# Two-layer graph network: neighbour sums, then edge-filtered messages, with layer norms

A Trainium2 kernel in raw Bass, and a series of changes to it. Each change is traced through the code, then its result is given.

After a set-up block, the next block walks 403 tiles of 1024 edges: GpSimd gathers source rows by indirect DMA, the tensor engine sums them with one-hot matmuls into windows of 42 nodes in `bank[0]`, and the vector engine adds each window into `aggT`. The same loop computes the hidden edge features `hid`, which the sync engine stores tile by tile in `hid_d`, and plans the tables `sorted_d`, parts of which it zeroes from `zero`. `layer0_nodes` then makes the layer-0 node outputs. `layer1_edges` reloads `hid`, forms the filtered messages, scatters them into `sorted_d` and sums them in blocks of 512 rows, and `layer1_nodes` finishes the output. Engines run their own programs and are ordered by explicit semaphores, many of them primed so that the first trip needs no special case.

## The inputs

The reference program's inputs, by name, type and shape:

~~~text
x: float32 [12500, 128]
src: int32 [412500]
dst: int32 [412500]
edge_attr_50: float32 [412500, 50]
edge_weight: float32 [412500]
L0_gnn_W1: float32 [128, 128]
L0_gnn_b1: float32 [128]
L0_gnn_W2: float32 [128, 128]
L0_gnn_b2: float32 [128]
L1_gnn_lin1_w: float32 [128, 128]
L1_gnn_nn_w1: float32 [128, 50]
L1_gnn_nn_b1: float32 [128]
L1_gnn_nn_w2: float32 [128, 128]
L1_gnn_nn_b2: float32 [128]
L1_gnn_lin2_w: float32 [128, 128]
L1_gnn_lin2_b: float32 [128]
~~~

## The kernel

This version passes the check below. Parts that the changes do not touch are left out, as marked.

~~~python
from contextlib import ExitStack
import concourse.bass as bass
from concourse import mybir
D = 128
P = 128
N = 12500
E = 412500
GAUSS = 50
UNIT = 512
G = UNIT // P
UNITS = -(-N // UNIT)
NPAD = UNITS * UNIT
SUB = 8
HALF = SUB // 2
HE = HALF * P
TE = SUB * P
T = -(-E // TE)
EPAD = T * TE
NGRP = -(-T // P)
WIN = 42
KEEP = 3 * WIN
MAXJOBS = T * (-(-N // WIN))
LN_EPS = 1e-5
CREDIT = 4
CUTOFF = 10.0
PI = 3.141592653589793
MAGIC = 1.5 * 2.0 ** 23
NB = NPAD // P
RW = 132
BLOCK = 512
PARTS = 4
PT = -(-T // PARTS)
PART_COLS = PT * SUB
TURN = 3
SLOTS = TURN * PT
PART_ROWS = SLOTS * BLOCK
TABLES = 2
TABLE_PARTS = PARTS // TABLES
TABLE_TILES = TABLE_PARTS * PT
TABROWS = TABLE_PARTS * PART_ROWS
BEHIND = 4
SUMMING = T - PT - BEHIND
PAIRS = NB + SUB
PLAN_STEPS = 9
assert SUMMING % 2 == 0 and TABLE_TILES % 2 == 0
assert PT * TE // BLOCK + NB < SLOTS and NB < PT
def edge_network_kernel(nc, x_rows, x_cols, src_cols, dst_cols, w_cols, dst_rows,
                        attr_cols, W1, b1, W2, b2, lin1T, nn1T, nn2T, nnb2, lin2T, lin2b, out):
    f32, i32, i16, bf16 = mybir.dt.float32, mybir.dt.int32, mybir.dt.int16, mybir.dt.bfloat16
    ALU = mybir.AluOpType
    ACT = mybir.ActivationFunctionType
    AX = mybir.AxisListType
    ds = bass.ds
    ctx = ExitStack()
    with ctx:
        def sb(name, shape, dt):
            return ctx.enter_context(nc.sbuf_tensor(name, shape, dt))
        def sem(name):
            return ctx.enter_context(nc.semaphore(name))
        dst16 = nc.dram_tensor("dst16", [T, TE], i16, kind="Internal").ap()
        base_d = nc.dram_tensor("base_d", [NGRP * P, 1], i32, kind="Internal").ap()
        nwin_d = nc.dram_tensor("nwin_d", [NGRP * P, 1], i32, kind="Internal").ap()
        hid_d = nc.dram_tensor("hidden", [T + 1, P, 2, HE], f32, kind="Internal").ap()
        x1_d = nc.dram_tensor("x1_d", [NPAD, D], f32, kind="Internal").ap()
        h1_parts = nc.dram_tensor("h1_parts", [NPAD, 3 * D], bf16, kind="Internal").ap()
        spare = nc.dram_tensor("spare", [32, 16], f32, kind="Internal").ap()
        sorted_d = [nc.dram_tensor(f"sorted_messages{k}", [TABROWS + TE, RW], f32, kind="Internal").ap() for k in range(TABLES)]
        srci = sb("srci", [P, T * SUB], i32)
        dstf = sb("dstf", [P, T * SUB], f32)
        wgt = sb("wgt", [P, T * SUB], f32)
        rank = sb("rank", [P, T * SUB], f32)
        meta = sb("meta", [P, T * SUB, 2], f32)
# ... lines 73 to 84 left out
        slot_rows = sb("slot_rows", [P, SLOTS], f32)
        earlier = sb("earlier", [P, SUB, SUB], f32)
        cols = sb("cols", [P, P], f32)
        pidx = sb("pidx", [P, 1], f32)
        spare_rows = sb("spare_rows", [P, SUB], f32)
        half_pi = sb("half_pi", [P, 1], f32)
        eps = sb("eps", [P, 1], f32)
        ones3 = sb("ones3", [P, P], bf16)
        bias3 = {n: sb(f"bias3_{n}", [P, HE], bf16) for n in ("b2", "nnb2", "lin2b")}
        zero = sb("zero", [P, 8 * RW], f32)
        zero16 = sb("zero16", [P, P], bf16)
        ends = sb("ends", [P, PARTS * PT], i32)
        tail = sb("tail", [P, 1], i32)
        slot_node = sb("slot_node", [P, PARTS * SLOTS + TURN], i32)
        slot_row = sb("slot_row", [P, PARTS * SLOTS + TURN], i32)
        w_sb = {n: sb(f"w_{n}", [P, D], f32) for n in ("W1", "W2", "lin1T", "nn2T", "lin2T")}
        nn1 = sb("nn1", [P, D], f32)
        b1c = sb("b1c", [P, 1], f32)
        bank = [ctx.enter_context(nc.psum_tensor(f"bank{i}", [P, 512], f32)) for i in range(8)]
# ... lines 104 to 107 left out
        with ExitStack() as c0:
            def sb0(name, shape, dt):
                return c0.enter_context(nc.sbuf_tensor(name, shape, dt))
# ... lines 111 to 128 left out
            COLS = T * SUB
# ... lines 130 to 134 left out
            with nc.Block() as block:
                @block.sync
                def _(sp):
                    for i in range(NGRP):
                        sp.dma_start(rows_i[0:g[i], i, :], dst_rows[P * i:P * i + g[i], :]).then_inc(dst_in[i], 16)
                    sp.dma_start(wgt[:, :], w_cols).then_inc(w_in, 16)
                    sp.wait_ge(s_win, 1)
                    sp.dma_start(base_d[:, :].rearrange("(i p) o -> p i o", p=P), least[:, :].rearrange("p (i o) -> p i o", o=1), allow_slow_non_contiguous=True).then_inc(win_st, 16)
                    sp.dma_start(nwin_d[:, :].rearrange("(i p) o -> p i o", p=P), most[:, :].rearrange("p (i o) -> p i o", o=1), allow_slow_non_contiguous=True).then_inc(win_st, 16)
                    sp.wait_ge(win_st, 32)
                    sp.dma_start(base[:, 0:T], base_d[0:T, :].rearrange("t o -> o t").broadcast_to([P, T])).then_inc(s_tab, 16)
                    sp.dma_start(nwin[:, 0:T], nwin_d[0:T, :].rearrange("t o -> o t").broadcast_to([P, T])).then_inc(s_tab, 16)
                    for i in range(NGRP):
                        sp.wait_ge(dst_half, i + 1)
                        sp.dma_start(dst16[P * i:P * i + g[i], :], rows_h[0:g[i], i, :]).then_inc(s_st, 16)
                    sp.wait_ge(s_st, 16 * NGRP)
                    sp.wait_ge(s_tab, 32)
# ... lines 152 to 177 left out
                def _(pool):
                    pool.memset(nn1[:, :], 0.0).then_inc(padded, 1)
                    pool.memset(ones3[:, :], 0.0).then_inc(padded, 1)
                    for n in ("b2", "nnb2", "lin2b"):
                        pool.memset(bias3[n][:, :], 0.0).then_inc(padded, 1)
                    pool.memset(zero[:, :], 0.0).then_inc(s_pool, 1)
                    pool.memset(half_pi[:, :], PI / 2).then_inc(s_pool, 1)
                    pool.wait_ge(s_pool, 1)
# ... lines 186 to 193 left out
                    pool.wait_ge(padded, 5)
                    pool.memset(ones3[0:3, :], 1.0).then_inc(s_pool, 1)
                    pool.memset(upto[:, :], 1.0).then_inc(s_pool, 1)
                    pool.memset(ones[:, :], 1.0).then_inc(s_pool, 1)
# ... lines 198 to 200 left out
                    pool.iota(cols[:, :], pattern=[[1, P]], base=0, channel_multiplier=0,
                              allow_small_or_imprecise_dtypes=True).then_inc(s_pool, 1)
                    pool.iota(slot_rows[:, :], pattern=[[BLOCK, SLOTS]], base=0, channel_multiplier=0,
                              allow_small_or_imprecise_dtypes=True).then_inc(s_pool, 1)
                    pool.iota(pidx[:, :], pattern=[[0, 1]], base=0, channel_multiplier=1,
                              allow_small_or_imprecise_dtypes=True).then_inc(s_pool, 1)
                    pool.iota(spare_rows[:, :], pattern=[[P, SUB]], base=TABROWS, channel_multiplier=1,
                              allow_small_or_imprecise_dtypes=True).then_inc(s_pool, 1)
                    pool.wait_ge(s_pool, 18)
                    pool.affine_select(out=ident[:, :], in_=ident[:, :], compare_op=ALU.not_equal, fill=1.0,
# ... lines 211 to 220 left out
                    for i, n in enumerate(("b2", "nnb2", "lin2b")):
                        for k in range(3):
                            pool.dma_start(bias3[n][k:k + 1, :], bpart[0:1, k, i, :, :].rearrange("o a d -> o (a d)")).then_inc(s_b3, 16)
                    pool.wait_ge(s_b3, 16 * 9)
                    for s in range(SUB):
                        pool.wait_ge(gathered[s], 16)
                @block.vector
                def _(dve):
# ... lines 229 to 243 left out
                    dve.tensor_copy(bpart[:, :, :, 1:4, :].rearrange("o k i a d -> o (k i) a d"),
                                    bpart[:, :, :, 0:1, :].rearrange("o k i a d -> o (k i) a d")
                                    .broadcast_to([1, 9, 3, D])).then_inc(s_split, 1)
                    for i in range(NGRP):
                        dve.wait_ge(dst_in[i], 16)
# ... lines 249 to 280 left out
        with ExitStack() as c1:
            def sb1(name, shape, dt):
                return c1.enter_context(nc.sbuf_tensor(name, shape, dt))
            with ExitStack() as c2:
                def sb2(name, shape, dt):
                    return c2.enter_context(nc.sbuf_tensor(name, shape, dt))
# ... lines 287 to 310 left out
                bucket_counts, plan, planned, ends_ready, tail_steps = (
                    sem(n) for n in ("bucket_counts", "plan", "planned", "ends_ready", "tail_steps"))
                attr_padded, attr_in = sem("attr_padded"), sem("attr_in")
                z1_set, abs1, exp1, ln1, hid_set = (sem(n) for n in ("z1_set", "abs1", "exp1", "ln1", "hid_set"))
                hid_st = sem("hid_stored")
                blocks_cleared = sem("blocks_cleared")
                parts = [(q, q * PT, min((q + 1) * PT, T)) for q in range(PARTS)]
                def made(k, h):
                    return 2 * k + h + 1
                def taken_up(k, h):
                    return 2 * k + h + 3
                with nc.Block() as block:
                    @block.sync
                    def _(sp):
                        sp.dma_start(aggT[:, 0:NPAD], x_cols).then_inc(x_loaded, 16)
                        for n, v in (("W1", W1), ("W2", W2), ("lin1T", lin1T), ("nn2T", nn2T), ("lin2T", lin2T)):
                            sp.dma_start(w_sb[n][:, :], v).then_inc(weights_in, 16)
                        sp.dma_start(b1c[:, :], b1).then_inc(weights_in, 16)
                        def store_hidden(t):
                            wait_apart(sp, hid_set, taken_up(t, 1), passed_sp)
                            sp.dma_start(hid_d[ds(t, 1), :, :, :].rearrange("o p h e -> p (o h e)"), hid[:, :, :].rearrange("p h e -> p (h e)")).then_inc(hid_st, 16)
                        prime(sp, spare[16:17, :], hid_st, zero)
                        sp.wait_ge(attr_padded, 1)
                        end = sp.alloc_register("sp0_end")
                        for k in range(TABLES):
                            with sp.Fori(k * TABLE_TILES, min((k + 1) * TABLE_TILES, T)) as t:
                                wait_apart(sp, z1_set, made(t, 1), passed_sp)
                                sp.dma_start(attr[0:GAUSS + 1, :, :].rearrange("a h e -> a (h e)"), attr_cols[:, ds(t * TE, TE)]).then_inc(attr_in, 16)
                                store_hidden(t)
                                wait_apart(sp, ends_ready, t + 1, passed_sp)
                                sp.reg_load(end, ends[0:1, ds(t, 1)])
                                row = sp.snap(end, min_val=0, max_val=TABROWS - BLOCK)
                                sp.dma_start(sorted_d[k][ds(row, BLOCK), :].rearrange("(p g) d -> p (g d)", p=P // 2), zero[0:P // 2, :]).then_inc(blocks_cleared, 16)
                        store_hidden(T)
                        for q in range(PARTS):
                            sp.reg_load(end, ends[0:1, q * PT + NB:q * PT + NB + 1])
                            row = sp.snap(end, min_val=0, max_val=TABROWS - BLOCK)
                            sp.dma_start(sorted_d[q // TABLE_PARTS][ds(row, 2 * BLOCK), :].rearrange("(p g) d -> p (g d)", p=P),
                                         zero[:, :]).then_inc(blocks_cleared, 16)
                        sp.wait_ge(hid_st, 16 * (T + 2))
                        sp.wait_ge(blocks_cleared, 16 * (T + PARTS))
                        sp.wait_ge(weights_in, 16 * 6)
                        sp.wait_ge(x_loaded, 16)
                    @block.scalar
                    def _(act):
                        def soft_1(t, h):
                            act.wait_ge(z1_set, made(t, h))
                            act.wait_ge(hid_set, made(t, h))
# ... lines 359 to 381 left out
                    def _(pool):
                        jobs = TileTable(pool, "pool0", nwin)
                        with pool.Fori(0, T) as t:
                            windows = jobs.windows()
                            with pool.Fori(0, windows):
                                j = jobs.number()
                                for s in range(SUB):
                                    if s == HALF + 1:
                                        jobs.read_ahead(t)
                                    if s % HALF == 0:
                                        pool.wait_ge(gidx_ready[s // HALF], j + 1)
                                    wait_apart(pool, summed, SUB * j + s + 1, passed)
                                    pool.indirect_dma_start(
                                        xg[s][:, :], None, x_rows,
                                        bass.IndirectOffsetOnAxis(ap=gidx[s // HALF][:, s % HALF:s % HALF + 1], axis=0),
                                    ).then_inc(gathered[s], 16)
                                jobs.step()
                    @block.tensor
                    def _(pe):
                        def plan_part(q):
                            pe.wait_ge(bucket_counts, NB + q * PT)
                            nc.tensor.matmul(bank[5][0:NB, 0:1], counts[:, 0:NB], ones[:, 0:1], start=True, stop=True).then_inc(planned, 1)
                            pe.wait_ge(plan, PLAN_STEPS * q + 3)
                            nc.tensor.matmul(bank[5][:, 128:128 + NB], blocks[0:NB, :], before_col[0:NB, :], start=True, stop=True)
                            nc.tensor.matmul(bank[5][:, 256:256 + NB], blocks[0:NB, :], upto[0:NB, :], start=True, stop=True)
                            nc.tensor.matmul(bank[5][0:NB, 384:385], upto[0:NB, :], blocks[0:NB, 0:1], start=True, stop=True).then_inc(planned, 1)
                            pe.wait_ge(plan, PLAN_STEPS * q + 5)
                            nc.tensor.matmul(bank[4][:, 0:SLOTS], ones16[0:NB, :], at_or_past[0:NB, :], start=True, stop=True).then_inc(planned, 1)
                        nc.tensor.matmul(bank[0][:, 0:WIN], lower[:, :], zero16[:, 0:WIN], start=True, stop=True).then_inc(summed, SUB)
                        for h in range(2):
                            nc.tensor.matmul(bank[2 + h][:, :], ident[:, :], zero[:, 0:HE], start=True, stop=True).then_inc(z1_set, 1)
                        pe.sem_inc(counted, 1)
                        jobs = TileTable(pe, "pe0", nwin)
                        for q, first, past_last in parts:
                            plan_part(q)
                            with pe.Fori(first, past_last) as t:
# ... lines 418 to 422 left out
                                for s in range(SUB):
                                    ins = nc.tensor.matmul(in_tile, ones16[:, :], oha[:, s, :], start=(s == 0), stop=(s == SUB - 1))
                                ins.then_inc(counted, 1)
                                with pe.Fori(0, windows):
                                    j = jobs.number()
                                    pe.wait_ge(flushed, j + 2)
                                    pe.wait_ge(onehot_ready, j + 1)
                                    for s in range(SUB):
                                        if s == HALF:
                                            jobs.read_ahead(t)
                                        pe.wait_ge(gathered[s], 16 * (j + 2))
                                        nc.tensor.matmul(bank[0][:, 0:WIN], xg[s][:, :], onehot[:, s, :],
                                                         start=(s == 0), stop=(s == SUB - 1)).then_inc(summed, 1)
                                    jobs.step()
                                for h in range(2):
                                    pe.wait_ge(attr_in, 16 * (t + 1))
                                    pe.wait_ge(hid_set, taken_up(t, h))
                                    nc.tensor.matmul(bank[2 + h][:, :], nn1[:, :], attr[:, h, :], start=True, stop=True).then_inc(z1_set, 1)
                    @block.vector
                    def _(dve):
                        dve.sem_inc(rank_set, 1)
                        dve.sem_inc(seen_set, 1)
                        dve.sem_inc(hid_set, 2)
                        dve.sem_inc(bucket_counts, NB)
                        dve.memset(attr[:, :, :], 0.0).then_inc(attr_padded, 1)
                        def wide(ap, n):
                            return ap.rearrange("p (s o) -> p s o", o=1).broadcast_to([P, SUB, n])
                        def tall(ap, n):
                            return ap.rearrange("p (o w) -> p o w", o=1).broadcast_to([P, SUB, n])
                        def add_window(node, job):
                            dve.wait_ge(flushed, job)
                            dve.tensor_tensor(aggT[:, ds(node, WIN)], aggT[:, ds(node, WIN)], bank[0][:, 0:WIN],
                                              ALU.add).then_inc(flushed, 1)
                        def hidden(t, h):
                            dve.wait_ge(ln1, made(t, h))
                            dve.wait_ge(hid_st, 16 * (t + 1))
                            dve.scalar_tensor_tensor(hid[:, h, :], bank[2 + h][:, :], 0.0, soft1[h][:, :], ALU.max, ALU.add).then_inc(hid_set, 1)
                        def plan_part(q):
                            base_row = q % TABLE_PARTS * PART_ROWS
                            dve.wait_ge(planned, 3 * q + 1)
                            dve.tensor_copy(cnt_i[0:NB, :], bank[5][0:NB, 0:1]).then_inc(plan, 1)
                            dve.wait_ge(plan, PLAN_STEPS * q + 1)
                            dve.tensor_single_scalar(blocks_i[0:NB, :], cnt_i[0:NB, :], 9, ALU.arith_shift_right).then_inc(plan, 1)
                            dve.wait_ge(plan, PLAN_STEPS * q + 2)
                            dve.tensor_single_scalar(blocks[0:NB, :], blocks_i[0:NB, 0:1].broadcast_to([NB, P]), 1.0, ALU.add).then_inc(plan, 1)
                            dve.wait_ge(planned, 3 * q + 2)
                            dve.tensor_single_scalar(next_row[0:NB, :], bank[5][0:NB, 384:385], float(BLOCK), ALU.mult).then_inc(plan, 1)
                            dve.wait_ge(plan, PLAN_STEPS * q + 4)
                            dve.tensor_single_scalar(at_or_past[0:NB, :], slot_rows[0:NB, :], next_row[0:NB, 0:1], ALU.is_ge).then_inc(plan, 1)
                            dve.wait_ge(seen_set, q * PT + 1)
                            dve.wait_ge(ahead_set, q * PT)
                            dve.tensor_scalar(seen[:, :], bank[5][:, 128:128 + NB], float(BLOCK), float(base_row), ALU.mult, ALU.add).then_inc(plan, 1)
                            dve.tensor_scalar(ends[:, q * PT:q * PT + NB], bank[5][:, 256:256 + NB], float(BLOCK), float(base_row - BLOCK),
                                              ALU.mult, ALU.add).then_inc(plan, 1)
                            dve.wait_ge(plan, PLAN_STEPS * q + 7)
                            dve.tensor_scalar(ends[:, q * PT + NB:(q + 1) * PT], bank[5][:, 256 + NB - 1:256 + NB], float(BLOCK), float(base_row),
                                              ALU.mult, ALU.add).then_inc(ends_ready, PT)
                            dve.wait_ge(planned, 3 * q + 3)
                            at = slice(q * SLOTS, (q + 1) * SLOTS)
                            dve.tensor_single_scalar(slot_node[:, at], bank[4][:, 0:SLOTS], float(P), ALU.mult)
                            dve.scalar_tensor_tensor(used[:, :], bank[4][:, 0:SLOTS], NB - 0.5, slot_rows[:, :], ALU.is_lt, ALU.mult).then_inc(plan, 1)
                            dve.wait_ge(plan, PLAN_STEPS * q + 8)
                            dve.tensor_single_scalar(slot_row[:, at], used[:, :], float(base_row), ALU.add).then_inc(plan, 1)
                            dve.wait_ge(plan, PLAN_STEPS * (q + 1))
                        dve.tensor_copy(fixed_cols, cols[:, 0:NB]).then_inc(fixed_set, 1)
                        dve.tensor_copy(fixed_earlier, earlier[:, :, :]).then_inc(fixed_set, 1)
                        dve.wait_ge(fixed_set, 2)
                        dve.sem_inc(flushed, 1)
                        jobs = TileTable(dve, "dve0", nwin, base)
                        last = dve.alloc_register("dve0_last_node")
                        dve.reg_mov(last, 0)
                        for q, first, past_last in parts:
                            plan_part(q)
                            with dve.Fori(first, past_last) as t:
                                here = dve.snap(t * SUB, min_val=0, max_val=(T - 1) * SUB)
                                dve.tensor_single_scalar(rel[:, :], dstf[:, ds(here, SUB)], basef[:, ds(t, 1)], ALU.subtract).then_inc(rel_set, 1)
                                dve.wait_ge(rank_set, t + 1)
                                dve.wait_ge(counted, t + 1)
                                dve.tensor_tensor(oha[:, :, :], tall(fixed_cols, NB), wide(bucket16[:, ds(here, SUB)], NB),
                                                  ALU.is_equal).then_inc(oha_set, 1)
                                windows = jobs.windows()
                                with dve.Fori(0, windows):
                                    j = jobs.number()
                                    node = jobs.first_node()
                                    before = dve.snap(last, min_val=0, max_val=NPAD - WIN)
                                    dve.wait_ge(rel_set, t + j + 1)
                                    dve.wait_ge(summed, SUB * (j + 1))
# ... lines 510 to 520 left out
                                dve.tensor_tensor(pair[:, :, :], wide(bucket16[:, ds(here, SUB)], SUB), tall(bucket16[:, ds(here, SUB)], SUB),
                                                  ALU.is_equal).then_inc(pair_set, 1)
                                dve.wait_ge(counted, t + 2)
                                dve.wait_ge(seen_set, t + 1)
                                dve.tensor_tensor(ahead, above, seen[:, :], ALU.add).then_inc(ahead_set, 1)
# ... lines 526 to 550 left out
                        dve.tensor_single_scalar(tail[:, :], turns_f[:, 1:2], MAGIC, ALU.subtract)
            layer0_nodes(nc, sem, sb1, aggT, x_rows, x1_d, h1_parts, w_sb, b1c, bias3, ones3, ident, eps, zero, spare, bank, landed)
        with ExitStack() as c4:
            layer1_edges(nc, sem, lambda n, s, d: c4.enter_context(nc.sbuf_tensor(n, s, d)), dst16, hid_d,
                         h1_parts, sorted_d, dstf, rank, meta, cols, basef, base, nwin, pidx, spare_rows,
                         ones3, landed, bias3, w_sb["nn2T"], bank, aggT, slot_node, slot_row, tail)
        with ExitStack() as c6:
            layer1_nodes(nc, sem, lambda n, s, d: c6.enter_context(nc.sbuf_tensor(n, s, d)), x1_d, aggT, w_sb["lin2T"],
                         bias3, ones3, ident, eps, zero, spare, bank, out)
def done(c, h):
    return 2 * c + h + CREDIT + 1
def freed(c, h):
    return 2 * c + h + CREDIT - 1
class TileTable:
    def __init__(self, engine, name, nwin, base=None):
        self.engine, self.nwin, self.base = engine, nwin, base
        self.job, self.count, self.next_count, self.node, self.next_node = (
            engine.alloc_register(f"{name}_{r}") for r in ("job", "count", "next_count", "node", "next_node"))
        engine.reg_mov(self.job, 0)
        engine.reg_load(self.next_count, nwin[0:1, 0:1])
        if base is not None:
            engine.reg_load(self.next_node, base[0:1, 0:1])
    def windows(self):
        self.engine.reg_mov(self.count, self.next_count)
        if self.base is not None:
            self.engine.reg_mov(self.node, self.next_node)
        return self.engine.snap(self.count, min_val=1, max_val=-(-N // WIN))
    def number(self):
        return self.engine.snap(self.job, min_val=0, max_val=MAXJOBS)
    def first_node(self):
        return self.engine.snap(self.node, min_val=0, max_val=NPAD - WIN)
# ... lines 582 to 590 left out
    def __init__(self, engine, name):
        self.engine = engine
        self.sent = [engine.alloc_register(f"{name}_sent{b}") for b in range(2)]
        for b in range(2):
            engine.reg_mov(self.sent[b], 0)
    def number(self, b):
        return self.engine.snap(self.sent[b], min_val=0, max_val=MAXJOBS)
    def step(self, b):
        self.engine.reg_add(self.sent[b], self.sent[b], 1)
# ... lines 600 to 610 left out
def count_bucket(dve, counts, bucket16, cols, hits, q, b):
    first, past_last = q * PART_COLS, min((q + 1) * PART_COLS, T * SUB)
    return dve.tensor_scalar(hits[:, 0:past_last - first], bucket16[:, first:past_last], cols[:, bass.ds(b, 1)], 0.0,
                             mybir.AluOpType.is_equal, mybir.AluOpType.add, accum_out=counts[:, bass.ds(b, 1)])
def prime(engine, spare, semaphore, zero):
    engine.dma_start(spare, zero[0:1, 0:16]).then_inc(semaphore, 16)
def wait_apart(engine, semaphore, value, passed):
    engine.wait_ge(semaphore, value)
    engine.sem_inc(passed, 1)
LN_STEPS = 2 + 3 * G
def ln_step(c, h, k):
    return LN_STEPS * (2 * c + h + 2) + k
def rows_done(c, h):
    return G * (2 * c + h + 3)
def rows_freed(c, h):
    return G * (2 * c + h + 1)
Y_SET, VAR_SET, LN_DONE = 1, 1 + 2 * G, LN_STEPS
# ... lines 628 to 664 left out
def unit_nodes(c, h):
    return bass.ds(c * 2 * UNIT + h * UNIT, UNIT)
def unit_rows(dram, c, h):
    return dram[unit_nodes(c, h), :].rearrange("(p g) d -> p g d", g=G)
def layer0_nodes(nc, sem, sbuf, aggT, x_rows, x1_d, h1_parts, w_sb, b1c, bias3, ones3, ident, eps, zero, spare, bank, landed):
    f32, bf16, i32 = mybir.dt.float32, mybir.dt.bfloat16, mybir.dt.int32
    ALU, ACT = mybir.AluOpType, mybir.ActivationFunctionType
# ... lines 672 to 684 left out
    with nc.Block() as block:
# ... lines 686 to 707 left out
        def _(pe):
            def first(c, h):
                k = h % 2
                pe.wait_ge(hid, freed(c, h))
                nc.tensor.matmul(bank[k][:, :], w_sb["W1"][:, :], aggT[:, unit_nodes(c, h)], start=True, stop=True).then_inc(up, 1)
            def second(c, h):
                k = h % 2
                pe.wait_ge(steps, ln_step(c, h - 2, Y_SET))
                nc.tensor.matmul(bank[2 + k][:, :], ones3[:, :], bias3["b2"][:, :], start=True, stop=False)
                pe.wait_ge(hid, done(c, h))
                for g in range(G):
                    ins = nc.tensor.matmul(bank[2 + k][:, g * P:g * P + P], hidT[k][:, g, :], w_sb["W2"][:, :],
# ... lines 720 to 728 left out
            def linear(c, h):
# ... lines 730 to 735 left out
                ins.then_inc(lin, 1)
                nc.tensor.matmul(bank[4 + k][:, :], w_sb["lin1T"][:, :], x1T[k][:, :], start=True, stop=True).then_inc(h1T_made, 1)
            for s in (up, down, turned, lin, h1T_made):
                pe.sem_inc(s, CREDIT)
            in_turn(pe, (3, first), (2, second), (1, turn), (1, linear))
        @block.scalar
        def _(act):
            def relu(c, h):
# ... lines 744 to 746 left out
                nc.scalar.activation(hidT[k][:, :, :], bank[k][:, :].rearrange("f (p g) -> f g p", g=G), ACT.Relu,
                                     bias=b1c[:, 0:1]).then_inc(hid, 1)
            def root(c, h):
                k = h % 2
# ... lines 751 to 777 left out
        def _(pool):
            for b in range(2):
                for h in range(2):
                    for k in range(HALF):
                        prime(pool, spare[16 + 8 * b + 4 * h + k:17 + 8 * b + 4 * h + k, :], landed[b][h], zero)
            for b in range(2):
                for h in range(2):
                    pool.wait_ge(landed[b][h], 16 * HALF)
# ... lines 786 to 814 left out
def layer1_edges(nc, sem, sbuf, dst16, hid_d, h1_parts, sorted_d, dstf, rank, meta, cols, basef, base, nwin,
# ... lines 816 to 843 left out
    def tail_pairs(engine):
        return engine.value_load(tail[0:1, 0:1], min_val=1, max_val=most_pairs)
# ... lines 846 to 849 left out
    with nc.Block() as block:
        @block.sync
        def _(sp):
# ... lines 853 to 855 left out
            begun = [[sp.alloc_register(f"sp1_begun{b}_{k}") for k in range(4)] for b in range(2)]
            def load_hidden(t):
                for b in range(2):
                    sp.reg_mov(begun[b][3], begun[b][2])
                    sp.reg_mov(begun[b][2], begun[b][1])
                    sp.reg_mov(begun[b][1], begun[b][0])
                    sp.reg_mov(begun[b][0], sent.sent[b])
                j = jobs.number()
                wait_apart(sp, z2_set, freed(j, 1), passed_sp)
                sp.dma_start(hid[:, :, :].rearrange("p h e -> p (h e)"), hid_d[ds(t + 1, 1), :, :, :].rearrange("o p h e -> p (o h e)")).then_inc(hid_in, 16)
            def load_windows(t, b):
                windows = jobs.windows()
                with sp.Fori(0, windows):
                    j = jobs.number()
                    node = jobs.first_node()
                    wait_apart(sp, oh_set, j + 1, passed_sp)
                    sp.dma_start(dstb[:, :], dst16[ds(t, 1), :].broadcast_to([P, TE])).then_inc(dstb_in, 16)
                    wait_apart(sp, taken, freed(j, 1), passed_sp)
                    sp.dma_start(h1w[0:KEEP, :], h1_parts[ds(node, WIN), :].rearrange("r (k d) -> k r d", k=3)).then_inc(h1w_in, 16)
                    jobs.read_ahead(t)
                    jobs.step()
                    sent.step(b)
            def find_blocks(c, k):
                sp.reg_load(at, slot_row[0:1, ds(first_slot(c, k), 1)])
            def written():
                for b in range(2):
                    for h in range(2):
                        wait_apart(sp, landed[b][h], room(sp.snap(begun[b][3], min_val=0, max_val=MAXJOBS)), passed_sp)
            def load_blocks(c, k, table, used=True):
                row = sp.snap(at, min_val=0, max_val=TABROWS - TURN * BLOCK)
                if used:
                    wait_apart(sp, summed1, first_slot(c, k), passed_sp)
                sp.dma_start(block_rows[k][:, :, :, :].rearrange("p u g d -> p u (g d)"),
                             table[ds(row, TURN * BLOCK), :].rearrange("(u p g) d -> p u (g d)", u=TURN, p=P)).then_inc(block_in[k], 16)
            def tile_beside_sums(c, k, table):
                t = c * 2 + (alone + k)
# ... lines 892 to 920 left out
        def _(pe):
            jobs = TileTable(pe, "pe1", nwin)
            def second_layer(t, j, h):
                pe.wait_ge(filt_set, freed(j, h))
                nc.tensor.matmul(bank[2 + h][:, :], ones3[:, :], bias3["nnb2"][:, :], start=True, stop=False)
                pe.wait_ge(hid_in, 16 * (t + 1))
                for s in range(HALF):
                    ins = nc.tensor.matmul(bank[2 + h][:, s * P:s * P + P], hid[:, h, s * P:s * P + P], nn2T[:, :],
# ... lines 929 to 938 left out
            def windows_of(t):
                windows = jobs.windows()
                with pe.Fori(0, windows):
                    j = jobs.number()
                    second_layer(t, j, 0)
                    second_layer(t, j, 1)
                    jobs.read_ahead(t)
                    take_h1(j, 0)
                    take_h1(j, 1)
                    jobs.step()
            def sum_turn(c, k):
                for u in range(TURN):
                    pe.wait_ge(added, first_slot(c, k) + u + 1)
                    pe.wait_ge(hot_set, first_slot(c, k) + u + 1)
                    for s in range(HALF):
                        ins = nc.tensor.matmul(sums[u][:, 0:P], block_rows[k][:, u, s, 0:D], hot[u][:, s, :],
                                               start=(s == 0), stop=(s == HALF - 1))
                    ins.then_inc(summed1, 1)
            for s in (z2_set, taken):
                pe.sem_inc(s, CREDIT)
            pe.sem_inc(summed1, TURN)
            with pe.Fori(0, alone) as t:
                windows_of(t)
            with pe.Fori(0, pairs) as c:
                for k in range(2):
                    windows_of(c * 2 + (alone + k))
                    sum_turn(c, k)
            with pe.Fori(0, tail_pairs(pe)) as c:
                for k in range(2):
                    sum_turn(c + pairs, k)
        @block.scalar
        def _(act):
            jobs = TileTable(act, "act1", nwin)
            sent = RowTable(act, "act1")
            def softplus_2(j, h):
                act.wait_ge(z2_set, done(j, h))
                act.wait_ge(filt_set, freed(j, h))
# ... lines 976 to 983 left out
            def windows_of(t, b):
                windows = jobs.windows()
                here = act.snap(t * SUB, min_val=0, max_val=(T - 1) * SUB)
                with act.Fori(0, windows):
                    j = jobs.number()
                    softplus_2(j, 0)
                    put_meta(b, 0, here)
                    jobs.read_ahead(t)
                    softplus_2(j, 1)
                    put_meta(b, 1, here)
                    jobs.step()
                    sent.step(b)
# ... lines 996 to 1016 left out
            def windows_of(t, b, table):
                windows = jobs.windows()
                with pool.Fori(0, windows):
                    j = jobs.number()
                    scatter(j, b, 0, table)
                    jobs.read_ahead(t)
                    scatter(j, b, 1, table)
                    jobs.step()
                    sent.step(b)
# ... lines 1026 to 1031 left out
        def _(dve):
# ... lines 1033 to 1061 left out
            def windows_of(t, b):
                windows = jobs.windows()
                j0 = jobs.number()
                here = dve.snap(t * SUB, min_val=0, max_val=(T - 1) * SUB)
                dve.wait_ge(rel_set, t + j0 + 1)
                dve.tensor_single_scalar(lowest[:, :], basef[:, ds(t, 1)], (WIN - 1) / 2, ALU.add)
                dve.tensor_tensor(rel0[:, :], pidx[:, :], basef[:, ds(t, 1)], ALU.add).then_inc(rel_set, 1)
                with dve.Fori(0, windows):
                    j = jobs.number()
                    dve.wait_ge(rel_set, t + j + 2)
                    one_hot(j)
                    find_rows(j, here)
                    jobs.read_ahead(t)
                    message(j, b, 0, here)
                    message(j, b, 1, here)
                    dve.tensor_single_scalar(lowest[:, :], lowest[:, :], float(WIN), ALU.add)
                    dve.tensor_single_scalar(rel0[:, :], rel0[:, :], float(WIN), ALU.add).then_inc(rel_set, 1)
                    jobs.step()
                    sent.step(b)
            def hot_block(c, k, u):
# ... lines 1082 to 1084 left out
                dve.tensor_tensor(hot[u][:, :, :], cols[:, :].rearrange("p (o n) -> p o n", o=1).broadcast_to([P, HALF, P]),
                                  block_rows[k][:, u, :, D:D + 1].broadcast_to([P, HALF, P]), ALU.is_equal).then_inc(hot_set, 1)
            def add_turn(c, k):
                for u in range(TURN):
# ... lines 1089 to 1114 left out
def layer1_nodes(nc, sem, sbuf, x1_d, aggT, lin2T, bias3, ones3, ident, eps, zero, spare, bank, out):
    f32 = mybir.dt.float32
    ALU, ACT = mybir.AluOpType, mybir.ActivationFunctionType
# ... lines 1118 to 1129 left out
        def _(sp):
            def load_x1(c, h):
                k = h % 2
                sp.wait_ge(steps, ln_step(c, h - 2, Y_SET))
                sp.dma_start(x1[k][:, :, :], node_rows(x1_d, c, h)).then_inc(x1_in[k], 16)
            in_turn(sp, (1, load_x1))
        @block.tensor
        def _(pe):
            def linear(u):
                k = u % 2
                pe.wait_ge(steps, ln_step(0, u - 2, Y_SET))
                nc.tensor.matmul(bank[2 + k][:, :], ones3[:, :], bias3["lin2b"][:, :], start=True, stop=False)
                for g in range(G):
                    at = u * UNIT + g * P
                    ins = nc.tensor.matmul(bank[2 + k][:, g * P:g * P + P], aggT[:, at:at + P], lin2T[:, :],
                                           start=False, stop=(g == G - 1))
                ins.then_inc(lin, 1)
            pe.sem_inc(lin, CREDIT)
            for u in range(UNITS):
                linear(u)
        @block.scalar
        def _(act):
            def root(c, h):
                k = h % 2
                act.wait_ge(steps, ln_step(c, h, VAR_SET))
                nc.scalar.activation(std[k][:, :], mean_var[k][:, :, 1], ACT.Sqrt, bias=eps[:, 0:1]).then_inc(std_set, 1)
            def norm(c, h):
                k = h % 2
                act.wait_ge(steps, ln_step(c, h, LN_DONE))
                wait_apart(act, stored[k], 16 * (c + h // 2 + 1), passed_act)
                for g in range(G):
                    nc.scalar.activation(o[k][:, g, :], y[k][:, g, :], ACT.Identity,
                                         bias=shift[k][:, g:g + 1], scale=rstd[k][:, g:g + 1]).then_inc(o_set, 1)
            act.sem_inc(std_set, CREDIT)
            act.sem_inc(o_set, 2 * G)
            in_turn(act, (0, root), (0, norm))
        @block.gpsimd
        def _(pool):
            def store(c, h):
                k = h % 2
                pool.wait_ge(o_set, rows_done(c, h))
                pool.dma_start(node_rows(out, c, h), o[k][:, :, :]).then_inc(stored[k], 16)
            for k in range(2):
                prime(pool, spare[24 + k:25 + k, :], stored[k], zero)
            in_turn(pool, (0, store))
            for k in range(2):
                pool.wait_ge(stored[k], 16 * (1 + (UNITS + 1 - k) // 2))
        @block.vector
        def _(dve):
            def residual(c, h):
                k = h % 2
                dve.wait_ge(o_set, rows_freed(c, h))
                dve.wait_ge(lin, done(c, h))
                dve.wait_ge(x1_in[k], 16 * (c + h // 2 + 1))
                dve.tensor_tensor(y[k][:, :, :], bank[2 + k][:, :].rearrange("p (g d) -> p g d", g=G),
                                  x1[k][:, :, :], ALU.add).then_inc(steps, 1)
                layer_norm_stats(dve, steps, passed, c, h, y[k], stats[k], mean_var[k])
            def factors(c, h):
                k = h % 2
                dve.wait_ge(std_set, done(c, h))
                wait_apart(dve, o_set, rows_freed(c, h), passed)
                layer_norm_factors(dve, steps, passed, c, h, mean_var[k], std[k], rstd[k], shift[k])
            dve.sem_inc(steps, 2 * LN_STEPS)
            in_turn(dve, (0, residual), (0, factors))
_OUTS = [((NPAD, D), "float32")]
def kernel(x, src, dst, edge_attr_50, edge_weight, L0_gnn_W1, L0_gnn_b1, L0_gnn_W2, L0_gnn_b2,
# ... lines 1196 to 1222 left out
    args = {n: nc.dram_tensor(n, a.shape, mybir.dt.from_np(a.dtype), kind="ExternalInput").ap() for n, a in ins.items()}
    out = nc.dram_tensor("out", (NPAD, D), mybir.dt.float32, kind="ExternalOutput").ap()
# ... lines 1225 to 1228 left out
~~~

## The check

Each version is built for the chip and then run in the instruction-level simulator with its race detector on. The run must end, and the outputs must be finite and agree with the reference within bounds. A version can fail by a data race (a PSUM bank conflict among them), a semaphore race, a deadlock, NaN or inf, wrong values, a read of memory that it has not written, or a refusal by the build. The simulator fills memory that was never written with NaN and refuses most reads of bytes that still belong to an earlier tile.

## Change 1, to the kernel above

~~~diff
--- before.py
+++ after.py
@@ -60,7 +60,7 @@
         dst16 = nc.dram_tensor("dst16", [T, TE], i16, kind="Internal").ap()
         base_d = nc.dram_tensor("base_d", [NGRP * P, 1], i32, kind="Internal").ap()
         nwin_d = nc.dram_tensor("nwin_d", [NGRP * P, 1], i32, kind="Internal").ap()
-        hid_d = nc.dram_tensor("hidden", [T + 1, P, 2, HE], f32, kind="Internal").ap()
+        hid_d = nc.dram_tensor("hidden", [T + 1, 2, P, HE], f32, kind="Internal").ap()
         x1_d = nc.dram_tensor("x1_d", [NPAD, D], f32, kind="Internal").ap()
         h1_parts = nc.dram_tensor("h1_parts", [NPAD, 3 * D], bf16, kind="Internal").ap()
         spare = nc.dram_tensor("spare", [32, 16], f32, kind="Internal").ap()
@@ -91,7 +91,7 @@
         eps = sb("eps", [P, 1], f32)
         ones3 = sb("ones3", [P, P], bf16)
         bias3 = {n: sb(f"bias3_{n}", [P, HE], bf16) for n in ("b2", "nnb2", "lin2b")}
-        zero = sb("zero", [P, 8 * RW], f32)
+        zero = sb("zero", [P, 4 * RW], f32)
         zero16 = sb("zero16", [P, P], bf16)
         ends = sb("ends", [P, PARTS * PT], i32)
         tail = sb("tail", [P, 1], i32)
@@ -328,7 +328,7 @@
                         sp.dma_start(b1c[:, :], b1).then_inc(weights_in, 16)
                         def store_hidden(t):
                             wait_apart(sp, hid_set, taken_up(t, 1), passed_sp)
-                            sp.dma_start(hid_d[ds(t, 1), :, :, :].rearrange("o p h e -> p (o h e)"), hid[:, :, :].rearrange("p h e -> p (h e)")).then_inc(hid_st, 16)
+                            sp.dma_start(hid_d[ds(t, 1), :, :, :].rearrange("o h p e -> p (o h) e"), hid[:, :, :]).then_inc(hid_st, 16)
                         prime(sp, spare[16:17, :], hid_st, zero)
                         sp.wait_ge(attr_padded, 1)
                         end = sp.alloc_register("sp0_end")
@@ -340,13 +340,13 @@
                                 wait_apart(sp, ends_ready, t + 1, passed_sp)
                                 sp.reg_load(end, ends[0:1, ds(t, 1)])
                                 row = sp.snap(end, min_val=0, max_val=TABROWS - BLOCK)
-                                sp.dma_start(sorted_d[k][ds(row, BLOCK), :].rearrange("(p g) d -> p (g d)", p=P // 2), zero[0:P // 2, :]).then_inc(blocks_cleared, 16)
+                                sp.dma_start(sorted_d[k][ds(row, BLOCK), :].rearrange("(p g) d -> p (g d)", p=P), zero[:, :]).then_inc(blocks_cleared, 16)
                         store_hidden(T)
                         for q in range(PARTS):
                             sp.reg_load(end, ends[0:1, q * PT + NB:q * PT + NB + 1])
                             row = sp.snap(end, min_val=0, max_val=TABROWS - BLOCK)
-                            sp.dma_start(sorted_d[q // TABLE_PARTS][ds(row, 2 * BLOCK), :].rearrange("(p g) d -> p (g d)", p=P),
-                                         zero[:, :]).then_inc(blocks_cleared, 16)
+                            sp.dma_start(sorted_d[q // TABLE_PARTS][ds(row, 2 * BLOCK), :].rearrange("(k p g) d -> p k (g d)", k=2, p=P),
+                                         zero[:, :].rearrange("p (o e) -> p o e", o=1).broadcast_to([P, 2, 4 * RW])).then_inc(blocks_cleared, 16)
                         sp.wait_ge(hid_st, 16 * (T + 2))
                         sp.wait_ge(blocks_cleared, 16 * (T + PARTS))
                         sp.wait_ge(weights_in, 16 * 6)
@@ -862,7 +862,7 @@
                     sp.reg_mov(begun[b][0], sent.sent[b])
                 j = jobs.number()
                 wait_apart(sp, z2_set, freed(j, 1), passed_sp)
-                sp.dma_start(hid[:, :, :].rearrange("p h e -> p (h e)"), hid_d[ds(t + 1, 1), :, :, :].rearrange("o p h e -> p (o h e)")).then_inc(hid_in, 16)
+                sp.dma_start(hid[:, :, :], hid_d[ds(t + 1, 1), :, :, :].rearrange("o h p e -> p (o h) e")).then_inc(hid_in, 16)
             def load_windows(t, b):
                 windows = jobs.windows()
                 with sp.Fori(0, windows):
~~~

The change stores `hid_d` with its halves ahead of the partitions, halves the width of `zero`, and rewrites the hidden store and load and the clearing DMAs. Two things are to be checked: whether `store_hidden` and `load_hidden` place each element of `hid` at the same address of `hid_d`, and whether the clearing DMAs still zero exactly the same rows of `sorted_d`, with every read of `zero` inside its new width.

Both DMAs slice one tile of `hid_d`, [1, 2, 128, 512], and `"o h p e -> p (o h) e"` turns it into [128, 2, 512], the shape of `hid[:, :, :]`. `store_hidden(t)` puts `hid[p, h, e]` at `hid_d[t, h, p, e]`; `load_hidden` reads `hid_d[t + 1, h, p, e]` into `hid[p, h, e]`. Each element has one address for both.

`zero` is [128, 528]. The loop's clear moves 128 × 528 = 67584 floats, exactly 512 rows of 132. The last clears view 1024 rows as [128, 2, 528] and read `zero` twice through the broadcast. The priming matmuls read `zero[:, 0:HE]`, 512 columns, and `prime` reads 16.

Rows named by column 100 of `ends` are cleared at tile 100 and again for q = 0; columns 201 and 302 recur the same way for q = 1 and 2. The Trainium skill's "DMA: Bandwidth & Descriptors" spreads a DMA over the largest count up to 16 that divides both slowest dimensions. These are 128 and 128, so a later hidden store, awaited through `hid_st` and `hid_set`, uses all 16 engines, and its strongly ordered increments follow the earlier clear.

Verdict: it passes the check.

Result: the version passed the check.

## Change 2, on top of change 1

This one passes the check and is taken as given; later changes start from it.

~~~diff
--- before.py
+++ after.py
@@ -39,6 +39,8 @@
 TABLE_TILES = TABLE_PARTS * PT
 TABROWS = TABLE_PARTS * PART_ROWS
 BEHIND = 4
+SPIN = 6
+SPIN0 = 3
 SUMMING = T - PT - BEHIND
 PAIRS = NB + SUB
 PLAN_STEPS = 9
@@ -438,6 +440,7 @@
                                     pe.wait_ge(attr_in, 16 * (t + 1))
                                     pe.wait_ge(hid_set, taken_up(t, h))
                                     nc.tensor.matmul(bank[2 + h][:, :], nn1[:, :], attr[:, h, :], start=True, stop=True).then_inc(z1_set, 1)
+                                spin(nc, bank[1], ones3, bias3, SPIN0)
                     @block.vector
                     def _(dve):
                         dve.sem_inc(rank_set, 1)
@@ -561,6 +564,9 @@
     return 2 * c + h + CREDIT + 1
 def freed(c, h):
     return 2 * c + h + CREDIT - 1
+def spin(nc, unread, ones3, bias3, times):
+    for _ in range(times):
+        nc.tensor.matmul(unread[:, :], ones3[:, :], bias3["b2"][:, :], start=True, stop=True)
 class TileTable:
     def __init__(self, engine, name, nwin, base=None):
         self.engine, self.nwin, self.base = engine, nwin, base
@@ -959,10 +965,12 @@
             pe.sem_inc(summed1, TURN)
             with pe.Fori(0, alone) as t:
                 windows_of(t)
+                spin(nc, bank[7], ones3, bias3, SPIN)
             with pe.Fori(0, pairs) as c:
                 for k in range(2):
                     windows_of(c * 2 + (alone + k))
                     sum_turn(c, k)
+                    spin(nc, bank[7], ones3, bias3, SPIN)
             with pe.Fori(0, tail_pairs(pe)) as c:
                 for k in range(2):
                     sum_turn(c + pairs, k)
~~~

## Change 3, on top of change 2

~~~diff
--- before.py
+++ after.py
@@ -62,7 +62,7 @@
         dst16 = nc.dram_tensor("dst16", [T, TE], i16, kind="Internal").ap()
         base_d = nc.dram_tensor("base_d", [NGRP * P, 1], i32, kind="Internal").ap()
         nwin_d = nc.dram_tensor("nwin_d", [NGRP * P, 1], i32, kind="Internal").ap()
-        hid_d = nc.dram_tensor("hidden", [T + 1, 2, P, HE], f32, kind="Internal").ap()
+        hid_d = nc.dram_tensor("hidden", [T + 1, P, 2, HE], f32, kind="Internal").ap()
         x1_d = nc.dram_tensor("x1_d", [NPAD, D], f32, kind="Internal").ap()
         h1_parts = nc.dram_tensor("h1_parts", [NPAD, 3 * D], bf16, kind="Internal").ap()
         spare = nc.dram_tensor("spare", [32, 16], f32, kind="Internal").ap()
~~~

The change declares `hid_d` as `[T + 1, P, 2, HE]` and leaves the patterns of its store and load as they were. Two things are to be checked: whether `"o h p e -> p (o h) e"` over the new shape gives both DMAs a DRAM side they may pair with `hid[:, :, :]`, and whether `load_hidden` returns every element to the place in `hid` from which `store_hidden` took it.

The slice of `hid_d` is now [1, 128, 2, 512], so in `"o h p e -> p (o h) e"` the letter h counts 128 and p counts 2. The DRAM side is [2, 128, 512] against [128, 2, 512], 131072 elements each; `load_windows` likewise pairs `h1w[0:KEEP, :]` with a [3, 42, 128] source. Store and load use the same two patterns, so the load undoes the store.

What changes is the engine count. By the Trainium skill's "DMA: Bandwidth & Descriptors", slowest dimensions 2 and 128 give two engines, where 128 and 128 gave 16.

Tile 100's clear and the q = 0 clear after the loop both take their row from column 100 of `ends`, so both write the same 512 rows of `sorted_d[0]`. SP waits for `blocks_cleared` only after the second. Between them it waits for hidden stores, through `hid_set`, and for `attr` loads, through `z1_set`; 51 partitions give those three engines. On SP's queue, engines 3 to 15 at least therefore have no awaited completion between the two clears. Both clears write zeros, so a chip's data would not suffer, but the second write is a race.

Verdict: it fails with a data race.

Result: the version failed with a data race.

~~~text
RaceCondition: Single-core race (core 0)
WRITE(sorted_messages0) without proper synchronization with prior op WRITE(sorted_messages0) that updates blocks_cleared to 1616, but this WRITE only waited on blocks_cleared >= 0. Both are SDMA packets (numbered per (queue, engine) ring, over the whole run, in the order their producers registered them): prior is packets on HWDGE queue of SP (qSPDynamicHW) engines 0,1,2,3,4,5,6,7,8,9,10,11,12,13,14,15 (#323 on engine 0); current is packets on HWDGE queue of SP (qSPDynamicHW) engines 0,1,2,3,4,5,6,7,8,9,10,11,12,13,14,15 (#1231 on engine 0): same ring (engine 0), but no packet from #323 up to ( [cut]
[cut]
~~~

## Change 4, on top of change 2

~~~diff
--- before.py
+++ after.py
@@ -965,12 +965,10 @@
             pe.sem_inc(summed1, TURN)
             with pe.Fori(0, alone) as t:
                 windows_of(t)
-                spin(nc, bank[7], ones3, bias3, SPIN)
             with pe.Fori(0, pairs) as c:
                 for k in range(2):
                     windows_of(c * 2 + (alone + k))
                     sum_turn(c, k)
-                    spin(nc, bank[7], ones3, bias3, SPIN)
             with pe.Fori(0, tail_pairs(pe)) as c:
                 for k in range(2):
                     sum_turn(c + pairs, k)
~~~

The change removes both `spin` calls from the tensor engine's loops in `layer1_edges` and keeps the one in the first edge loop. Two things are to be checked: whether no instruction depends on what the removed matmuls write to `bank[7]`, and whether the waits and increments around `windows_of` and `sum_turn` order the remaining matmuls without them.

Each `spin` here issues six matmuls of `ones3` and `bias3["b2"]` with `start=True, stop=True`, which leave the layer-0 bias `b2` in `bank[7]`. The bias of `layer1_edges` is `bias3["nnb2"]`, and `second_layer` puts it into `bank[2 + h]` with a `start=True` matmul of its own. `sum_turn` opens every group with `start=(s == 0)`. Apart from `spin`, the tensor program of `layer1_edges` is the one printed at the top, whose loops end in `windows_of(t)` and `sum_turn(c, k)`, so its readers need nothing that `spin` writes.

The removed matmuls carry no wait and no `then_inc`, so every semaphore keeps its count. `sum_turn` still waits for `added` and `hot_set` at `first_slot(c, k) + u + 1` and adds one to `summed1` for each of its three blocks, above the opening `pe.sem_inc(summed1, TURN)`. `second_layer` still waits for `filt_set` and for `hid_in` at 16(t + 1). The Trainium skill's "TensorE: Matmul & The Clock Gate" has matmuls start and complete in program order, so the remaining ones keep theirs.

Verdict: it passes the check.

Result: the version passed the check.
